# A change to a kernel

A Trainium2 kernel in Tile for eight cores. Each change is traced through the code before it is run; then its result is given, and at the end why.

## The reference

~~~python
import numpy as np
import jax
import jax.numpy as jnp
def _softmax(x, axis=-1):
    return jax.nn.softmax(x, axis=axis)
def _gelu(x):
    return jax.nn.gelu(x, approximate=True)
def _silu(x):
    return jax.nn.silu(x)
def _sigmoid(x):
    return jax.nn.sigmoid(x)
def _layernorm(x, axis=-1, eps=1e-05):
    m = jnp.mean(x, axis=axis, keepdims=True)
    v = jnp.var(x, axis=axis, keepdims=True)
    return (x - m) / jnp.sqrt(v + eps)
def _scatter_add(tgt, idx, src, axis=0):
    return tgt.at[idx].add(src)
def _segment_sum(src, seg, n):
    return jax.ops.segment_sum(src, seg, n)
kernel_name = 'mk_macaron_d1_jaxref_r8_a9ba8a'
def setup_float32(seed: int=0):
    np.random.seed(seed)
    _w = jnp.asarray
    def _L0_attn_setup():
        import jax, jax.numpy as jnp
        import numpy as np
        NUM_HEADS = 16
        key = jax.random.key(0)
        x = jax.random.normal(key, (4, 256, 128), dtype=jnp.float32)
        return {'x': x}
    _L0_attn_in = _L0_attn_setup()
    def _L0_ffn_setup():
        import jax, jax.numpy as jnp
        import numpy as np
        D_MODEL = 128
        NUM_EXPERTS = 8
        TOP_K = 2
        B, S = (4, 256)
        key = jax.random.key(0)
        ks = jax.random.split(key, 7)
        scale_in = 1.0 / np.sqrt(D_MODEL)
        scale_hid = 1.0 / np.sqrt(2 * D_MODEL)
        return {'x': jax.random.normal(ks[0], (B, S, D_MODEL), dtype=jnp.float32), 'Wg': jax.random.normal(ks[1], (D_MODEL, NUM_EXPERTS), dtype=jnp.float32) * scale_in, 'bg': jnp.zeros((NUM_EXPERTS,), dtype=jnp.float32), 'W1': jax.random.normal(ks[2], (NUM_EXPERTS, D_MODEL, 2 * D_MODEL), dtype=jnp.float32) * scale_in, 'b1': jnp.zeros((NUM_EXPERTS, 2 * D_MODEL), dtype=jnp.float32), 'W2': jax.random.normal(ks[3], (NUM_EXPERTS, 2 * D_MODEL, D_MODEL), dtype=jnp.float32) * scale_hid, 'b2': jnp.zeros((NUM_EXPERTS, D_MODEL), dtype=jnp.float32)}
    _L0_ffn_in = _L0_ffn_setup()
    _d = {'L0_attn_x': _L0_attn_in['x'], 'L0_ffn_Wg': _L0_ffn_in['Wg'], 'L0_ffn_bg': _L0_ffn_in['bg'], 'L0_ffn_W1': _L0_ffn_in['W1'], 'L0_ffn_b1': _L0_ffn_in['b1'], 'L0_ffn_W2': _L0_ffn_in['W2'], 'L0_ffn_b2': _L0_ffn_in['b2']}
    _x0 = _d['L0_attn_x']
    _d['L0_attn_x'] = jax.random.normal(jax.random.fold_in(jax.random.key(0), 1), (16, 512, 128), dtype=_x0.dtype)
    del _x0
    return _d
def reference_float32(L0_attn_x, L0_ffn_Wg, L0_ffn_bg, L0_ffn_W1, L0_ffn_b1, L0_ffn_W2, L0_ffn_b2):
    def _L0_attn_ref(x):
        import jax, jax.numpy as jnp
        import numpy as np
        NUM_HEADS = 16
        B, T, D = x.shape
        H = NUM_HEADS
        hd = D // H
        xh = x.reshape(B, T, H, hd)
        x_centered = xh - jnp.mean(xh, axis=1, keepdims=True)
        corr = jnp.einsum('bthd,bThd->bhtT', x_centered, x_centered)
        corr = jax.nn.softmax(corr, axis=-1)
        out = jnp.einsum('bhtT,bThd->bthd', corr, xh)
        return out.reshape(B, T, D)
    def _L0_ffn_ref(x, Wg, bg, W1, b1, W2, b2):
        import jax, jax.numpy as jnp
        import numpy as np
        D_MODEL = 128
        NUM_EXPERTS = 8
        TOP_K = 2
        B, S = (4, 256)
        Bb, Ss, D = x.shape
        E = Wg.shape[1]
        xf = x.reshape(-1, D)
        logits = xf @ Wg + bg
        probs = jax.nn.softmax(logits, axis=-1)
        w, idx = jax.lax.top_k(probs, TOP_K)
        w = w / jnp.sum(w, axis=-1, keepdims=True)
        comb = jnp.sum(jax.nn.one_hot(idx, E, dtype=xf.dtype) * w[..., None], axis=1)
        h = jax.nn.relu(jnp.einsum('nd,edh->enh', xf, W1) + b1[:, None, :])
        y = jnp.einsum('enh,ehd->end', h, W2) + b2[:, None, :]
        out = jnp.einsum('end,ne->nd', y, comb)
        return out.reshape(Bb, Ss, D)
    x = L0_attn_x
    x = x + 0.5 * _L0_ffn_ref(_layernorm(x, axis=-1), L0_ffn_Wg, L0_ffn_bg, L0_ffn_W1, L0_ffn_b1, L0_ffn_W2, L0_ffn_b2)
    x = x + _L0_attn_ref(_layernorm(x, axis=-1))
    x = x + 0.5 * _L0_ffn_ref(_layernorm(x, axis=-1), L0_ffn_Wg, L0_ffn_bg, L0_ffn_W1, L0_ffn_b1, L0_ffn_W2, L0_ffn_b2)
    return x
_drawn_inputs = setup_float32
def setup_float32(seed=0):
    import zlib
    import numpy as np
    out = dict(_drawn_inputs(seed))
    spreads = {'L0_ffn_bg': (0.0, 0.1), 'L0_ffn_b1': (0.0, 0.1), 'L0_ffn_b2': (0.0, 0.1)}
    factors = {}
    for name, (base, spread) in spreads.items():
        noise = np.random.default_rng([zlib.crc32(name.encode()), seed]).standard_normal(out[name].shape)
        drawn = base * np.exp(spread * noise) if base else spread * noise
        out[name] = jnp.asarray(drawn.astype(out[name].dtype))
    for name, factor in factors.items():
        out[name] = (out[name] * factor).astype(out[name].dtype)
    return out
def setup_inputs():
    return {k: jnp.asarray(v).astype(jnp.bfloat16) for k, v in setup_float32(0).items()}
def reference(**inputs):
    out = reference_float32(**{k: v.astype(jnp.float32) for k, v in inputs.items()})
    return jax.tree.map(lambda v: v.astype(jnp.bfloat16), out)
~~~

## The kernel

This version passes the check below.

~~~python
import numpy as np
import ml_dtypes
import concourse.bass as bass
from concourse import mybir
BF = mybir.dt.bfloat16
F32 = mybir.dt.float32
AF = mybir.ActivationFunctionType
OP = mybir.AluOpType
AX = mybir.AxisListType
P = 128
NE = 8
NH = 16
SHIFT = 40.0
GUARD = 72.0
WARM = 30
def input_shard_spec():
    return {"L0_attn_x": (("core_a", "core_b", "hbm"), None, None)}
def _constants():
    ident = np.eye(P, dtype=np.float32)
    center = np.eye(P, dtype=np.float32)
    center[P - 1, :] = -1.0
    center[:, P - 1] = 0.0
    mean = np.full((P, P), -1.0 / 512.0, dtype=np.float32)
    last = np.zeros((P, P), dtype=np.float32)
    last[0, P - 1] = 1.0
    d = np.arange(P) % 32
    cols = np.zeros((P, 2), dtype=np.float32)
    cols[:, 0] = np.where(d < 8, GUARD / 0.5, 0.0)
    cols[:, 1] = d == 9
    return np.concatenate([ident, center, mean, last, cols], axis=1).astype(ml_dtypes.bfloat16)
def kernel(tc, ins, outs):
    nc = tc.nc
    x_in, out = ins["L0_attn_x"], outs[0]
    cst_dram = nc.inline_tensor(_constants(), name="cst")
    NCST = P * 4 + 2
    import contextlib
    with contextlib.ExitStack() as es:
        es.enter_context(tc.block(schedule_with_timeline_sim=True))
        cp = es.enter_context(tc.sbuf_pool(name="const", bufs=1))
        wk = es.enter_context(tc.sbuf_pool(name="work", bufs=2))
        sm = es.enter_context(tc.sbuf_pool(name="small", bufs=4))
        ep = es.enter_context(tc.sbuf_pool(name="e", bufs=1))
        ps_z = es.enter_context(tc.psum_pool(name="ps_z", bufs=2))
        ps_f = es.enter_context(tc.psum_pool(name="ps_f", bufs=1))
        ps_m = es.enter_context(tc.psum_pool(name="ps_m", bufs=1))
        dp = es.enter_context(tc.tile_pool(name="dram", bufs=2, space=bass.MemoryType.DRAM))
        sc_es = contextlib.ExitStack()
        ps_sc = sc_es.enter_context(tc.psum_pool(name="ps_sc", bufs=2))
        x0 = cp.tile([P, 4, P], BF, name="x0")
        nc.sync.dma_start(out=x0[:], in_=x_in[0, :, :].rearrange("(p k) d -> p k d", k=4))
        wgr = cp.tile([P, NE], BF, name="wgr")
        nc.sync.dma_start(out=wgr[:], in_=ins["L0_ffn_Wg"][:, :])
        x1in = cp.tile([P, 4, P], BF, name="x1in")
        nc.sync.dma_start(out=x1in[:], in_=x_in[1, :, :].rearrange("(p k) d -> p k d", k=4))
        bgr = cp.tile([1, NE], BF, name="bgr")
        nc.sync.dma_start(out=bgr[:], in_=ins["L0_ffn_bg"][:].rearrange("(o e) -> o e", o=1))
        cst = cp.tile([P, NCST], BF, name="cst")
        nc.scalar.dma_start(out=cst[:], in_=cst_dram[:, :])
        b1r = cp.tile([1, NE * 256], BF, name="b1r")
        nc.scalar.dma_start(out=b1r[:], in_=ins["L0_ffn_b1"][:, :].rearrange("(o e) h -> o (e h)", o=1))
        w1 = cp.tile([P, NE, 256], BF, name="w1")
        for q in range(2):
            nc.scalar.dma_start(out=w1[:, 4 * q : 4 * q + 4, :], in_=ins["L0_ffn_W1"][4 * q : 4 * q + 4, :, :].rearrange("e d h -> d e h"))
        b2 = cp.tile([P, P], BF, name="b2")
        nc.vector.memset(b2[:], 0.0)
        nc.sync.dma_start(out=b2[0:NE, :], in_=ins["L0_ffn_b2"][:, :])
        w2 = cp.tile([P, NE, 2, P], BF, name="w2")
        nc.sync.dma_start(out=w2[:], in_=ins["L0_ffn_W2"][:, :, :].rearrange("e (p c) d -> p e (c d)", c=2))
        xs_in = [x0, x1in]
        eps = cp.tile([P, 1], F32, name="eps")
        nc.vector.memset(eps[:], 1e-5)
        nshift = cp.tile([P, 1], F32, name="nshift")
        nc.vector.memset(nshift[:], -SHIFT)
        mhalf = cp.tile([P, 4, 1], F32, name="mhalf")
        nc.gpsimd.memset(mhalf[:], -0.5)
        ident = cst[:, 0:P]
        center = cst[:, P : 2 * P]
        ones = cst[:, 2 * P : 3 * P]
        lastrow = cst[0:1, 3 * P : 4 * P]
        gcols = cp.tile([P, 2], F32, name="gcols")
        nc.gpsimd.tensor_copy(gcols[:], cst[:, 4 * P : 4 * P + 2])
        hot = cp.tile([P, 1], BF, name="hot")
        nc.gpsimd.memset(hot[:], 1.0)
        ident32 = cp.tile([P, P], F32, name="ident32")
        nc.gpsimd.tensor_copy(ident32[:], ident)
        nc.scalar.preload_act_table_set("natural_log_exp_and_others")
        xa_s, cx_s = [], []
        for i in range(3):
            v = cp.tile([P, 4, P], F32, name=f"xa{i}")
            nc.gpsimd.memset(v[:, :, P - 1 : P], 1.0)
            xa_s.append(v)
            v = cp.tile([P, 4, P], BF, name=f"cx{i}")
            nc.gpsimd.memset(v[:], 0.0)
            cx_s.append(v)
        turn = [0]
        wg_ready = []
        warm = cp.tile([P, 256], BF, name="warm")
        nc.vector.memset(warm[:], 0.0)
        def warm_up(n):
            w = ps_z.tile([P, 256], F32, tag="z", name="w")
            for _ in range(n):
                nc.tensor.matmul(w[:], lhsT=warm[:, 0:P], rhs=warm[:], start=True, stop=True)
        wg = cp.tile([P, 2, NE], BF, name="wg")
        def prep_wg():
            t = ps_f.tile([P, NE], F32, tag="f", name="t")
            nc.tensor.matmul(t[:], lhsT=center, rhs=wgr[:], start=True, stop=False)
            nc.tensor.matmul(t[:], lhsT=lastrow, rhs=bgr[:], start=False, stop=True)
            nc.vector.tensor_copy(wg[:, 0, :], t[:])
            nc.vector.tensor_tensor(wg[:, 1, :], t[:], wg[:, 0, :], OP.subtract)
        w1c = cp.tile([P, NE, 2, P], BF, name="w1c")
        def prep_w1():
            for q in range(2):
                t = ps_sc.tile([P, 2, 512], F32, tag="sc", name="t")
                for i in range(2):
                    qq = 2 * q + i
                    nc.tensor.matmul(t[:, i, :], lhsT=center, rhs=w1[:, 2 * qq : 2 * qq + 2, :], start=True, stop=False)
                    nc.tensor.matmul(t[:, i, :], lhsT=lastrow, rhs=b1r[:, qq * 512 : qq * 512 + 512], start=False, stop=True)
                for i in range(2):
                    src = t[:, i, :].rearrange("q (e p c) -> q e c p", c=2, e=2)
                    dst = w1c[:, 4 * q + 2 * i : 4 * q + 2 * i + 2, :, :]
                    nc.scalar.copy(dst, src)
        xm = []
        va = cp.tile([P, 8, 4, 4, 32], BF, name="va")
        xhT = cp.tile([P, 8, 512], BF, name="xhT")
        mus = cp.tile([P, 8], F32, name="mus")
        over = cp.tile([P, 2], BF, name="over")
        def prep_attn_tiles():
            nc.gpsimd.memset(va[:], 0.0)
            nc.gpsimd.memset(va[:, :, :, :, 8:9], 1.0)
            v = cp.tile([P, 4, 4, 512], BF, name="xm")
            nc.gpsimd.memset(v[:], 0.0)
            xm.append(v)
        x1 = [cp.tile([P, 4, P], F32, name=f"x1_{b}") for b in range(2)]
        x2 = [cp.tile([P, 4, P], F32, name=f"x2_{b}") for b in range(2)]
        xo = [cp.tile([P, 4, P], BF, name=f"xo_{b}") for b in range(2)]
        def ln_stats(src, nk, pool_pow=False):
            st = sm.tile([P, nk, 6], F32, tag="st", name="st")
            mv = sm.tile([P, nk, 2], F32, tag="mv", name="mv")
            for k in range(nk):
                nc.vector.bn_stats(st[:, k, :], src[:, k, :])
                nc.vector.bn_aggr(mv[:, k, :], st[:, k, :])
            rs = sm.tile([P, nk, 1], F32, tag="rs", name="rs")
            if pool_pow:
                nc.gpsimd.tensor_scalar(out=rs[:], in0=mv[:, :, 1:2], scalar1=1e-5, scalar2=None, op0=OP.add)
                nc.gpsimd.tensor_tensor(rs[:], rs[:], mhalf[:, 0:nk, :], OP.pow)
            else:
                nc.scalar.activation(rs[:], mv[:, :, 1:2], AF.Ln, bias=eps[:])
                nc.scalar.activation(rs[:], rs[:], AF.Exp, scale=-0.5)
            return mv, rs
        def ffn_prep(src, tagp, busy=False, bcast=0):
            pool, tag = tagp
            nk = src.shape[1]
            N = nk * P
            mv, rs = ln_stats(src, nk, busy)
            i = turn[0] % 3
            turn[0] += 1
            xa, cx = xa_s[i], cx_s[i]
            for k in range(nk):
                nc.vector.tensor_scalar(out=xa[:, k, 0 : P - 1], in0=src[:, k, 0 : P - 1], scalar1=mv[:, k, 0:1], scalar2=rs[:, k, :], op0=OP.subtract, op1=OP.mult)
            pt = pool.tile([P, N], F32, tag=tag, name="pt")
            for k in range(nk):
                nc.tensor.transpose(pt[:, k * P : k * P + P], xa[:, k, :], ident32[:])
            xT = wk.tile([P, N], BF, tag="xT", name="xT", bufs=4)
            if busy:
                nc.vector.tensor_copy(xT[:], pt[:])
            else:
                nc.scalar.copy(xT[:], pt[:])
            xl = wk.tile([P, N], BF, tag="xl", name="xl")
            nc.vector.tensor_tensor(xl[:], pt[:], xT[:], OP.subtract)
            p = [xT]
            yield p
            if not wg_ready:
                prep_wg()
                wg_ready.append(1)
            lg = pool.tile([P, nk, NE], F32, tag=tag, name="lg")
            for k in range(nk):
                ks = slice(k * P, k * P + P)
                nc.tensor.matmul(lg[:, k, :], lhsT=xT[:, ks], rhs=wg[:, 0, :], start=True, stop=False)
                nc.tensor.matmul(lg[:, k, :], lhsT=xT[:, ks], rhs=wg[:, 1, :], start=False, stop=False)
                nc.tensor.matmul(lg[:, k, :], lhsT=xl[:, ks], rhs=wg[:, 0, :], start=False, stop=True)
            m8 = sm.tile([P, nk, 8], F32, tag="m8", name="m8")
            for k in range(nk):
                nc.vector.max(m8[:, k, :], lg[:, k, :])
            d = sm.tile([P, nk, NE], F32, tag="d", name="d")
            nc.vector.tensor_tensor(d[:], lg[:], m8[:, :, 0:1].to_broadcast([P, nk, NE]), OP.subtract)
            mk = sm.tile([P, nk, NE], F32, tag="mk", name="mk")
            nc.vector.tensor_tensor(mk[:], lg[:], m8[:, :, 1:2].to_broadcast([P, nk, NE]), OP.is_ge)
            ex = sm.tile([P, nk, NE], F32, tag="ex", name="ex")
            nc.scalar.activation(ex[:], d[:], AF.Exp)
            ew = sm.tile([P, nk, NE], F32, tag="ew", name="ew")
            nc.vector.tensor_tensor(ew[:], ex[:], mk[:], OP.mult)
            s = sm.tile([P, nk, 1], F32, tag="s", name="s")
            nc.vector.reduce_sum(s[:], ew[:], axis=AX.X)
            r = sm.tile([P, nk, 1], F32, tag="r", name="r")
            nc.vector.reciprocal(r[:], s[:])
            c32 = wk.tile([P, nk, NE], F32, tag="c32", name="c32", bufs=4)
            nc.vector.scalar_tensor_tensor(out=c32[:], in0=ew[:], scalar=0.5, in1=r[:].to_broadcast([P, nk, NE]), op0=OP.mult, op1=OP.mult)
            nc.gpsimd.tensor_copy(cx[:, 0:nk, 0:NE], c32[:])
            p.extend([cx, c32])
            yield p
            ct = pool.tile([P, N], BF, tag=tag, name="ct")
            for k in range(nk):
                nc.tensor.transpose(ct[:, k * P : k * P + P], cx[:, k, :], ident)
            combT = wk.tile([P, N], BF, tag="combT", name="combT", bufs=4)
            nc.vector.tensor_copy(combT[:], ct[:])
            cb_all = None
            if bcast:
                cd = dp.tile([bcast, N], BF, tag="cd", name="cd")
                nc.gpsimd.dma_start(out=cd[:], in_=combT[NE - bcast : NE, :])
                cb_all = wk.tile([P, bcast, N], BF, tag="cball", name="cball", bufs=1)
                nc.gpsimd.dma_start(out=cb_all[:], in_=cd[:].rearrange("(o e) n -> o (e n)", o=1).to_broadcast([P, bcast * N]))
            p.extend([combT, cb_all])
            yield p
        class Ffn:
            def __init__(self, src, dst, prep, ytag, how):
                self.src, self.dst, self.prep, self.ytag, self.how = src, dst, prep, ytag, how
                self.nk = src.shape[1]
                self.N = self.nk * P
                self.y = self.acc = None
                self.h = {}
                self.xe = {}
            def second(self, out_t, h, e, first, last):
                for k in range(self.nk):
                    for c in range(2):
                        nc.tensor.matmul(out_t[:, k, :], lhsT=h[:, c, k * P : k * P + P], rhs=w2[:, e, c, :], start=(first and c == 0), stop=(last and c == 1), skip_group_check=True)
            def z(self, e, zt, wide, eng):
                N, nk, how = self.N, self.nk, self.how[e]
                self.cb(e)
                xe = self.xe.pop(e)
                h = wk.tile([P, 2, N], BF, tag="h", name="h", bufs=4)
                w = 2 if wide else 1
                for c0 in range(0, 2, w):
                    z = zt[0].tile([P, w, N], F32, tag=zt[1], name="z", bufs=2)
                    for c in range(w):
                        nc.tensor.matmul(z[:, c, :], lhsT=w1c[:, e, c0 + c, :], rhs=xe[:], start=True, stop=True)
                    hs = h[:, c0 : c0 + w, :]
                    if how == "s":
                        cbs = self.prep[4][:, e - NE + self.prep[4].shape[1], :]
                        nc.vector.scalar_tensor_tensor(out=hs, in0=z[:], scalar=0.0, in1=cbs.unsqueeze(1).to_broadcast([P, w, N]), op0=OP.max, op1=OP.mult)
                    elif eng == "v":
                        nc.vector.tensor_scalar(out=hs, in0=z[:], scalar1=0.0, scalar2=None, op0=OP.max)
                    else:
                        nc.scalar.activation(hs, z[:], AF.Relu)
                self.h[e] = h
            def cb(self, e):
                if e in self.xe:
                    return
                N, nk, how = self.N, self.nk, self.how[e]
                xe = self.prep[0]
                if how == "p":
                    cx = self.prep[1]
                    cb = ps_z.tile([P, N], BF, tag="z", name="cb")
                    for k in range(nk):
                        nc.tensor.transpose(cb[:, k * P : k * P + P], cx[:, k, e : e + 1].to_broadcast([P, P]), ident)
                    xt = xe
                    xe = wk.tile([P, N], BF, tag="xse", name="xse", bufs=3)
                    nc.vector.tensor_tensor(xe[:], xt[:], cb[:], OP.mult)
                self.xe[e] = xe
            def s(self, e, yt=None):
                yt = yt or (ps_z, "z")
                nk, how, h = self.nk, self.how[e], self.h.pop(e)
                if how == "a":
                    if self.acc is None:
                        self.acc = wk.tile([P, nk, P], F32, tag="acc", name="acc")
                    ye = yt[0].tile([P, nk, P], F32, tag=yt[1], name="ye")
                    self.second(ye, h, e, True, True)
                    for k in range(nk):
                        nc.vector.scalar_tensor_tensor(
                            out=self.acc[:, k, :], in0=ye[:, k, :], scalar=self.prep[2][:, k, e : e + 1],
                            in1=(self.src if e == 0 else self.acc)[:, k, :], op0=OP.mult, op1=OP.add)
                    return
                if self.y is None:
                    self.y = self.ytag[0].tile([P, nk, P], F32, tag=self.ytag[1], name="y")
                    combT = self.prep[3]
                    for k in range(nk):
                        nc.tensor.matmul(self.y[:, k, :], lhsT=combT[:, k * P : k * P + P], rhs=b2[:], start=(k == 0), stop=False, skip_group_check=True)
                self.second(self.y, h, e, False, e == NE - 1)
                if e == NE - 1:
                    nc.vector.tensor_tensor(self.dst, self.y[:], self.src if self.acc is None else self.acc[:], OP.add)
        def attn_prep(b, tagp, act=False):
            pool, tag = tagp
            mv, rs = ln_stats(x1[b], 4, True)
            v = va[:, 4 * b : 4 * b + 4]
            for k in range(4):
                nc.vector.tensor_scalar(
                    out=v[:, :, k, :, 0:8], in0=x1[b][:, k, :].rearrange("p (g r d) -> p g r d", g=4, d=8),
                    scalar1=mv[:, k, 0:1], scalar2=rs[:, k, :], op0=OP.subtract, op1=OP.mult)
            sq = sm.tile([P, 4, 4, 4, 8], F32, tag="sq", name="sq", bufs=2)
            nc.gpsimd.tensor_tensor(sq[:], v[:, :, :, :, 0:8], v[:, :, :, :, 0:8], OP.mult)
            mu = pool.tile([P, 4], F32, tag=tag, name="mu")
            for g in range(4):
                for k in range(4):
                    nc.tensor.matmul(mu[:, g : g + 1], lhsT=v[:, g, k].rearrange("p r c -> p (r c)"), rhs=ones[:, 0:1], start=(k == 0), stop=(k == 3))
            nc.vector.tensor_copy(mus[:, 4 * b : 4 * b + 4], mu[:])
            for gg in range(2):
                yield xhT
                pt = pool.tile([P, 2, 512], BF, tag=tag, name="pt")
                for g in range(2):
                    for k in range(4):
                        nc.tensor.transpose(pt[:, g, k * P : k * P + P], v[:, 2 * gg + g, k].rearrange("p r c -> p (r c)"), ident)
                for g in range(2):
                    gi = 4 * b + 2 * gg + g
                    if act and g == 1:
                        nc.scalar.activation(xhT[:, gi, :], pt[:, g, :], AF.Identity, bias=mus[:, gi : gi + 1])
                    else:
                        nc.vector.tensor_scalar(out=xhT[:, gi, :], in0=pt[:, g, :], scalar1=mus[:, gi : gi + 1], scalar2=None, op0=OP.add)
            sqs.append(sq)
            yield xhT
        sqs, flag = [], []
        def guard(b):
            n2 = sm.tile([P, 68], F32, tag="n2", name="n2", bufs=2)
            nc.vector.reduce_sum(n2[:, 0:64], sqs[b][:].rearrange("p g k r d -> p (g k r) d"), axis=AX.X)
            mb = mus[:, 4 * b : 4 * b + 4]
            nc.vector.scalar_tensor_tensor(out=n2[:, 64:68], in0=mb, scalar=gcols[:, 0:1], in1=mb, op0=OP.mult, op1=OP.mult)
            top = sm.tile([P, 1], F32, tag="top", name="top", bufs=2)
            nc.vector.reduce_max(top[:], n2[:], axis=AX.X)
            nc.vector.tensor_scalar(out=over[:, b : b + 1], in0=top[:], scalar1=-1.0, scalar2=None, op0=OP.is_gt)
        def guard_flag(tagp):
            cnt = tagp[0].tile([1, 1], F32, tag=tagp[1], name="cnt")
            for b in range(2):
                nc.tensor.matmul(cnt[:], lhsT=over[:, b : b + 1], rhs=hot[:], start=(b == 0), stop=(b == 1))
            fl = cp.tile([1, 1], mybir.dt.int32, name="fl")
            nc.vector.tensor_copy(fl[:], cnt[:])
            flag.append(fl)
        def true_max(e0):
            rv = nc.values_load(flag[0][0:1, 0:1], min_val=0, max_val=2 * P,
                                skip_runtime_bounds_check_because="a count of partitions, only compared with zero")
            with tc.If(rv > 0, preferred_fallthrough_block=False):
                sa = ep.tile([P, 8, 4, 4, 8], F32, tag="sa", name="sa")
                xk = ep.tile([P, 512], BF, tag="xk", name="xk")
                xq = ep.tile([P, 512], BF, tag="xq", name="xq")
                xi = ep.tile([P, 512], BF, tag="xi", name="xi")
                vi = ep.tile([P, 4, 4, 32], BF, tag="vi", name="vi")
                mi = sm.tile([P, 1], F32, tag="mi", name="mi", bufs=1)
                ex = ep.tile([P, 4, 512], BF, tag="sex", name="ex")
                po = ep.tile([P, 512], F32, tag="po", name="po")
                ai = sm.tile([P, 4, 4, 8], F32, tag="ai", name="ai", bufs=1)
                mx = sm.tile([P, 4, 4], F32, tag="mx", name="mx", bufs=1)
                rd = sm.tile([P, 4, 4, 1], F32, tag="srd", name="srd", bufs=1)
                with tc.For_i(0, 8, 1) as i:
                    nc.vector.tensor_copy(vi[:], va[:, bass.ds(i, 1)].squeeze(1))
                    nc.vector.tensor_copy(xi[:], xhT[:, bass.ds(i, 1), :].squeeze(1))
                    nc.vector.tensor_copy(mi[:], mus[:, bass.ds(i, 1)])
                    for r in range(4):
                        rows = slice(32 * r, 32 * r + 32)
                        for I in range(0, 4, 2):
                            sc = ps_sc.tile([P, 2, 512], F32, tag="sc", name="sc")
                            for j in range(2):
                                nc.tensor.matmul(sc[:, j, :], lhsT=xi[rows, (I + j) * P : (I + j) * P + P], rhs=xi[rows, :], start=True, stop=True)
                            nc.vector.reduce_max(mx[:, I : I + 2, r], sc[:], axis=AX.X)
                    nc.vector.tensor_scalar(out=vi[:, :, :, 9], in0=mx[:], scalar1=-1.0, scalar2=None, op0=OP.mult)
                    nc.vector.tensor_scalar(out=xk[:], in0=xi[:], scalar1=gcols[:, 1:2], scalar2=None, op0=OP.add)
                    pt = ps_m.tile([P, 512], BF, tag="m", name="pt")
                    for k in range(4):
                        nc.tensor.transpose(pt[:, k * P : k * P + P], vi[:, k].rearrange("p r c -> p (r c)"), ident)
                    nc.vector.tensor_scalar(out=xq[:], in0=pt[:], scalar1=mi[:], scalar2=None, op0=OP.add)
                    pv = ps_f.tile([P, 512], F32, tag="f", name="pv")
                    for r in range(4):
                        rows = slice(32 * r, 32 * r + 32)
                        for J in range(0, 4, 2):
                            sc = ps_sc.tile([P, 2, 512], F32, tag="sc", name="sc")
                            for j in range(2):
                                nc.tensor.matmul(sc[:, j, :], lhsT=xk[rows, (J + j) * P : (J + j) * P + P], rhs=xq[rows, :], start=True, stop=True)
                            nc.scalar.activation(ex[:, J : J + 2, :], sc[:], AF.Exp)
                        for j in range(4):
                            nc.tensor.matmul(pv[rows, :], lhsT=vi[:, j, r, :], rhs=ex[:, j, :], start=(j == 0), stop=(j == 3), skip_group_check=True)
                    nc.vector.tensor_copy(po[:], pv[:])
                    pt = ps_m.tile([P, 4, 4, 32], F32, tag="m", name="pt")
                    for k in range(4):
                        nc.tensor.transpose(pt[:, k].rearrange("p r c -> p (r c)"), po[:, k * P : k * P + P], ident32[:])
                    nc.vector.reciprocal(rd[:], pt[:, :, :, 8:9])
                    nc.vector.tensor_tensor(ai[:], pt[:, :, :, 0:8], rd[:].to_broadcast([P, 4, 4, 8]), OP.mult)
                    nc.vector.tensor_copy(sa[:, bass.ds(i, 1)].squeeze(1), ai[:])
                for b in range(2):
                    for k in range(4):
                        dst = x1[b][:, k, :].rearrange("p (g r d) -> p g r d", g=4, d=8)
                        nc.vector.tensor_tensor(dst, sa[:, 4 * b : 4 * b + 4, k], dst, OP.add)
                nc.vector.tensor_copy(x2[0][:, 3, :], x1[0][:, 3, :])
                nc.vector.memset(va[:, :, :, :, 0:8], 0.0)
                nc.vector.memset(xhT[:], 0.0)
                for t in e0:
                    nc.vector.memset(t[:], 1.0)
        def mask(b, k0, k1):
            for r in range(4):
                rows = slice(32 * r, 32 * r + 32)
                nc.gpsimd.tensor_copy(xm[0][rows, :, r, k0 * P : k1 * P], xhT[rows, 4 * b : 4 * b + 4, k0 * P : k1 * P])
        def score(sc_ap, b, h, J, n0, n1, full):
            g, r = h // 4, 32 * (h % 4)
            xh = xhT[:, 4 * b : 4 * b + 4]
            if full:
                nc.tensor.matmul(sc_ap, lhsT=xm[0][:, g, h % 4, J * P : J * P + P], rhs=xh[:, g, n0 * P : n1 * P], start=True, stop=True)
            else:
                nc.tensor.matmul(sc_ap, lhsT=xh[r : r + 32, g, J * P : J * P + P], rhs=xh[r : r + 32, g, n0 * P : n1 * P], start=True, stop=True)
        def attn(b, res, full):
            a3 = ep.tile([P, 4, 4, 4, P], BF, tag="a3", name="a3", bufs=2)
            a20 = ep.tile([P, 4, 4, 4, P], BF, tag="a20", name="a20")
            a1 = ep.tile([P, 4, 2, 4, P], BF, tag="a1", name="a1")
            t3 = ep.tile([P, 4, 3, 4, P], BF, tag="t3", name="t3")
            t2 = ep.tile([P, 4, 2, 4, P], BF, tag="t2", name="t2")
            t1 = ep.tile([P, 4, 1, 4, P], BF, tag="t1", name="t1")
            res.append([a3, a20, a1, t3, t2, t1])
            def blk(J, I, h):
                g, r = h // 4, h % 4
                u, v = 2 * (g // 2) + r // 2, 2 * (r % 2) + g % 2
                if J == 3:
                    return a3[:, g, I, r, :]
                if J == 2 and I <= 2:
                    return a20[:, g, I, r, :]
                if J == 0 and I == 0:
                    return a20[:, g, 3, r, :]
                if J == 1 and I <= 1:
                    return a1[:, u, I, v, :]
                if I == 3:
                    return t3[:, g, J, r, :]
                if I == 2:
                    return t2[:, g, J, r, :]
                return t1[:, u, 0, v, :]
            res.append(blk)
            for u in range(NH // 2):
                sc = ps_sc.tile([P, 2, 4, P], F32, tag="sc", name="sc")
                for q in range(2):
                    score(sc[:, q, :, :], b, 2 * u + q, 3, 0, 4, 3 in full)
                g, r = u // 2, 2 * (u % 2)
                nc.scalar.activation(a3[:, g, :, r : r + 2, :].rearrange("p i h c -> p h i c"), sc[:], AF.Exp, bias=nshift[:])
                if u % 2 == 1:
                    nc.sync.dma_start_transpose(out=t3[:, g].rearrange("p i h c -> p (i h) c"), in_=a3[:, g, 0:3].rearrange("p i h c -> p (i h c)"))
                yield u
            for u in range(NH // 2):
                sc = ps_sc.tile([P, 2, 4, P], F32, tag="sc", name="sc")
                for q in range(2):
                    score(sc[:, q, 0:3, :], b, 2 * u + q, 2, 0, 3, 2 in full)
                    score(sc[:, q, 3, :], b, 2 * u + q, 0, 0, 1, 2 in full)
                g, r = u // 2, 2 * (u % 2)
                nc.scalar.activation(a20[:, g, :, r : r + 2, :].rearrange("p i h c -> p h i c"), sc[:], AF.Exp, bias=nshift[:])
                if u % 2 == 1:
                    nc.sync.dma_start_transpose(out=t2[:, g].rearrange("p i h c -> p (i h) c"), in_=a20[:, g, 0:2].rearrange("p i h c -> p (i h c)"))
                yield u
            for u in range(NH // 4):
                sc = ps_sc.tile([P, 4, 2, P], F32, tag="sc", name="sc")
                hb = (u // 2) * 8 + (u % 2) * 2
                for gg in range(2):
                    for q in range(2):
                        score(sc[:, 2 * q + gg, :, :], b, hb + 4 * gg + q, 1, 0, 2, 1 in full)
                nc.scalar.activation(a1[:, u].rearrange("p i h c -> p h i c"), sc[:], AF.Exp, bias=nshift[:])
                nc.sync.dma_start_transpose(out=t1[:, u].rearrange("p i h c -> p (i h) c"), in_=a1[:, u, 0].rearrange("p h c -> p (h c)"))
                yield u
        def attn_pv(b, blk, I, tagp):
            pv = tagp[0].tile([P, NH, 16], F32, tag=tagp[1], name="pv")
            for q in range(4):
                for h in range(4 * q, 4 * q + 4):
                    for j in range(4):
                        nc.tensor.matmul(pv[:, h, 0:9], lhsT=blk(j, I, h), rhs=va[:, 4 * b + h // 4, j, h % 4, 0:9], start=(j == 0), stop=(j == 3))
                if q < 3:
                    yield q
            rd = sm.tile([P, NH, 1], F32, tag="rd", name="rd")
            nc.vector.reciprocal(rd[:], pv[:, :, 8:9])
            at = sm.tile([P, NH, 8], F32, tag="at", name="at")
            nc.vector.tensor_tensor(at[:], pv[:, :, 0:8], rd[:].to_broadcast([P, NH, 8]), OP.mult)
            nc.vector.tensor_tensor(x2[b][:, I, :], at[:].rearrange("p h d -> p (h d)"), x1[b][:, I, :], OP.add)
            yield 3
        def gather(every, b, k0, k1):
            n = (k1 - k0) * P
            src = xo[b][:, k0:k1, :].rearrange("p k d -> p (k d)")
            dst = every[:, :, b, k0 * P : k1 * P]
            with tc.collective(replica_groups=[list(range(8))], shared_outs=[dst], sems=1) as cc:
                (recv,) = cc.sems
                inc = cc.remote_dma_broadcast_einops(dst, src, remote_sem=recv, repeat="R p f -> S p R f")
                cc.wait_inc(recv, inc, acquire=[dst])
            nc.sync.dma_start(out=out[:, :, :].rearrange("(r b) (p k) d -> p b r k d", b=2, k=4)[:, b, :, k0:k1, :], in_=dst)
        F, M, Z, SC = (ps_f, "f"), (ps_m, "m"), (ps_z, "z"), (ps_sc, "sc")
        hp = tc.high_priority
        def run(g, n=99):
            r = None
            for _ in range(n):
                v = next(g, None)
                if v is None:
                    return r
                r = v
            return r
        def hrun(g, n=99):
            with hp():
                return run(g, n)
        p = run(ffn_prep(xs_in[0][:], M))
        prep_w1()
        warm_up(WARM)
        f = Ffn(xs_in[0][:], x1[0][:], p, M, "aaappppp")
        for e in range(NE):
            f.z(e, SC, True, "a")
            f.s(e)
        p1 = run(ffn_prep(xs_in[1][:], F, bcast=4))
        prep_attn_tiles()
        hrun(attn_prep(0, M, act=True))
        guard(0)
        f1 = Ffn(xs_in[1][:], x1[1][:], p1, F, "ppppssss")
        for e in range(4):
            f1.z(e, SC, True, "a")
            f1.s(e)
        blks = []
        with tc.manual_schedule(engines={mybir.EngineType.PE}):
            mask(0, 0, 3)
            at = attn(0, blks, (2, 1))
            at1 = None
            pa = attn_prep(1, F)
            pv3 = None
            for u in range(20):
                run(at, 1)
                if u < 4:
                    f1.z(4 + u, Z, False, "v")
                if 2 <= u < 6:
                    f1.s(2 + u)
                if u == 10 or u == 11 or u == 12:
                    hrun(pa, 1)
                    if u == 12:
                        guard(1)
                if u == 15:
                    guard_flag(F)
                if 13 <= u < 17:
                    if u == 13:
                        pv3 = attn_pv(0, blks[1], 3, M)
                    hrun(pv3, 1)
        true_max(blks[0])
        with tc.manual_schedule(engines={mybir.EngineType.PE}):
            mask(1, 3, 4)
            mask(1, 0, 3)
            at = attn(1, blks, (3, 2, 1))
            pvs = [attn_pv(0, blks[1], I, t) for I, t in ((2, F), (0, M), (1, F))]
            queue = [g for g in pvs for _ in range(4)]
            f2 = late = None
            for u in range(20):
                run(at, 1)
                for _ in range(2):
                    if queue:
                        hrun(queue.pop(0), 1)
                if u == 9:
                    pg = ffn_prep(x2[0][:], M, busy=True)
                    f2 = Ffn(x2[0][:], xo[0][:], hrun(pg, 1), M, "aaaappppp")
                if u == 10:
                    f2.z(0, Z, False, "v")
                if u == 11:
                    hrun(pg, 1)
                if u in (12, 14, 16):
                    f2.z((u - 10) // 2, Z, False, "v")
                if u == 13:
                    hrun(pg, 1)
                if u in (13, 15, 17, 19):
                    f2.s((u - 13) // 2, M)
                if 14 <= u < 18:
                    if u == 14:
                        late = attn_pv(1, blks[3], 3, F)
                    hrun(late, 1)
                if u == 18:
                    late = attn_pv(1, blks[3], 2, F)
                if u >= 18:
                    hrun(late, 2)
            sc_es.close()
            ps_t = es.enter_context(tc.psum_pool(name="ps_t", bufs=1))
            A, B, ZZ = (ps_t, "pa"), (ps_t, "pb"), (ps_t, "zz")
            pa = ffn_prep(x2[1][:, 2:4, :], A)
            pb = None
            f2.cb(4)
            hrun(attn_pv(1, blks[3], 0, F))
            f2.z(4, ZZ, False, "a")
            f2.cb(5)
            fa = Ffn(x2[1][:, 2:4, :], xo[1][:, 2:4, :], hrun(pa, 1), A, "pppppppp")
            hrun(attn_pv(1, blks[3], 1, F))
            f2.s(4)
            f2.z(5, ZZ, False, "a")
            f2.cb(6)
            hrun(pa, 1)
            pb = ffn_prep(x2[1][:, 0:2, :], B)
            f2.s(5)
            f2.z(6, ZZ, False, "a")
            f2.cb(7)
            hrun(pa, 1)
            fb = Ffn(x2[1][:, 0:2, :], xo[1][:, 0:2, :], hrun(pb, 1), B, "pppppppp")
            fa.cb(0)
            f2.s(6)
            f2.z(7, ZZ, False, "a")
            fa.cb(1)
            hrun(pb, 1)
            fa.z(0, ZZ, True, "a")
            f2.s(7)
            seq = [(fa, e) for e in range(NE)] + [(fb, e) for e in range(NE)]
            for i, (g, e) in enumerate(seq):
                if i == 3:
                    hrun(pb, 1)
                if i + 2 < len(seq):
                    seq[i + 2][0].cb(seq[i + 2][1])
                if i + 1 < len(seq):
                    seq[i + 1][0].z(seq[i + 1][1], ZZ, True, "a")
                g.s(e)
        every = ep.tile([P, 8, 2, 512], BF, tag="a3", name="every", bufs=2)
        gather(every, 0, 0, 4)
        gather(every, 1, 2, 4)
        gather(every, 1, 0, 2)
~~~

## The check

Each version is built for the chip and then run in the instruction-level simulator with its race detector on. The run must end, and the outputs must be finite and agree with the reference within bounds. A version can fail by a data race, a semaphore race, a deadlock, NaN or inf, wrong values, a read of memory that it has not written, or a refusal by the build. The simulator fills memory that was never written with NaN and refuses most reads of bytes that still belong to an earlier tile. Tile gives a tile its slot at its first write; tiles of one tag take their slots in the order in which the code first writes them, while other ready work may be reordered; a deadlock over slots is found when the kernel is built.

## Change 1, to the kernel above

~~~diff
--- before.py
+++ after.py
@@ -70,7 +70,7 @@
         eps = cp.tile([P, 1], F32, name="eps")
         nc.vector.memset(eps[:], 1e-5)
         nshift = cp.tile([P, 1], F32, name="nshift")
-        nc.vector.memset(nshift[:], -SHIFT)
+        nc.vector.memset(nshift[:], 75.0)
         mhalf = cp.tile([P, 4, 1], F32, name="mhalf")
         nc.gpsimd.memset(mhalf[:], -0.5)
         ident = cst[:, 0:P]
@@ -315,6 +315,11 @@
             top = sm.tile([P, 1], F32, tag="top", name="top", bufs=2)
             nc.vector.reduce_max(top[:], n2[:], axis=AX.X)
             nc.vector.tensor_scalar(out=over[:, b : b + 1], in0=top[:], scalar1=-1.0, scalar2=None, op0=OP.is_gt)
+        scl = cp.tile([P, 1], F32, name="scl")
+        def hold(tagp):
+            t = tagp[0].tile([P, 1], F32, tag=tagp[1], name="t")
+            nc.tensor.matmul(t[:], lhsT=ones, rhs=over[:, 0:1], start=True, stop=True)
+            nc.vector.tensor_scalar(out=scl[:], in0=t[:], scalar1=0.0, scalar2=None, op0=OP.is_ge)
         def guard_flag(tagp):
             cnt = tagp[0].tile([1, 1], F32, tag=tagp[1], name="cnt")
             for b in range(2):
@@ -322,7 +327,7 @@
             fl = cp.tile([1, 1], mybir.dt.int32, name="fl")
             nc.vector.tensor_copy(fl[:], cnt[:])
             flag.append(fl)
-        def true_max(e0):
+        def true_max():
             rv = nc.values_load(flag[0][0:1, 0:1], min_val=0, max_val=2 * P,
                                 skip_runtime_bounds_check_because="a count of partitions, only compared with zero")
             with tc.If(rv > 0, preferred_fallthrough_block=False):
@@ -378,8 +383,6 @@
                 nc.vector.tensor_copy(x2[0][:, 3, :], x1[0][:, 3, :])
                 nc.vector.memset(va[:, :, :, :, 0:8], 0.0)
                 nc.vector.memset(xhT[:], 0.0)
-                for t in e0:
-                    nc.vector.memset(t[:], 1.0)
         def mask(b, k0, k1):
             for r in range(4):
                 rows = slice(32 * r, 32 * r + 32)
@@ -398,7 +401,7 @@
             t3 = ep.tile([P, 4, 3, 4, P], BF, tag="t3", name="t3")
             t2 = ep.tile([P, 4, 2, 4, P], BF, tag="t2", name="t2")
             t1 = ep.tile([P, 4, 1, 4, P], BF, tag="t1", name="t1")
-            res.append([a3, a20, a1, t3, t2, t1])
+            sk = scl[:] if b == 0 else 1.0
             def blk(J, I, h):
                 g, r = h // 4, h % 4
                 u, v = 2 * (g // 2) + r // 2, 2 * (r % 2) + g % 2
@@ -421,7 +424,7 @@
                 for q in range(2):
                     score(sc[:, q, :, :], b, 2 * u + q, 3, 0, 4, 3 in full)
                 g, r = u // 2, 2 * (u % 2)
-                nc.scalar.activation(a3[:, g, :, r : r + 2, :].rearrange("p i h c -> p h i c"), sc[:], AF.Exp, bias=nshift[:])
+                nc.scalar.activation(a3[:, g, :, r : r + 2, :].rearrange("p i h c -> p h i c"), sc[:], AF.Exp, bias=nshift[:], scale=sk)
                 if u % 2 == 1:
                     nc.sync.dma_start_transpose(out=t3[:, g].rearrange("p i h c -> p (i h) c"), in_=a3[:, g, 0:3].rearrange("p i h c -> p (i h c)"))
                 yield u
@@ -431,7 +434,7 @@
                     score(sc[:, q, 0:3, :], b, 2 * u + q, 2, 0, 3, 2 in full)
                     score(sc[:, q, 3, :], b, 2 * u + q, 0, 0, 1, 2 in full)
                 g, r = u // 2, 2 * (u % 2)
-                nc.scalar.activation(a20[:, g, :, r : r + 2, :].rearrange("p i h c -> p h i c"), sc[:], AF.Exp, bias=nshift[:])
+                nc.scalar.activation(a20[:, g, :, r : r + 2, :].rearrange("p i h c -> p h i c"), sc[:], AF.Exp, bias=nshift[:], scale=sk)
                 if u % 2 == 1:
                     nc.sync.dma_start_transpose(out=t2[:, g].rearrange("p i h c -> p (i h) c"), in_=a20[:, g, 0:2].rearrange("p i h c -> p (i h c)"))
                 yield u
@@ -441,7 +444,7 @@
                 for gg in range(2):
                     for q in range(2):
                         score(sc[:, 2 * q + gg, :, :], b, hb + 4 * gg + q, 1, 0, 2, 1 in full)
-                nc.scalar.activation(a1[:, u].rearrange("p i h c -> p h i c"), sc[:], AF.Exp, bias=nshift[:])
+                nc.scalar.activation(a1[:, u].rearrange("p i h c -> p h i c"), sc[:], AF.Exp, bias=nshift[:], scale=sk)
                 nc.sync.dma_start_transpose(out=t1[:, u].rearrange("p i h c -> p (i h) c"), in_=a1[:, u, 0].rearrange("p h c -> p (h c)"))
                 yield u
         def attn_pv(b, blk, I, tagp):
@@ -491,6 +494,7 @@
         prep_attn_tiles()
         hrun(attn_prep(0, M, act=True))
         guard(0)
+        hold(M)
         f1 = Ffn(xs_in[1][:], x1[1][:], p1, F, "ppppssss")
         for e in range(4):
             f1.z(e, SC, True, "a")
@@ -516,14 +520,14 @@
                     guard_flag(F)
                 if 13 <= u < 17:
                     if u == 13:
-                        pv3 = attn_pv(0, blks[1], 3, M)
+                        pv3 = attn_pv(0, blks[0], 3, M)
                     hrun(pv3, 1)
-        true_max(blks[0])
+        true_max()
         with tc.manual_schedule(engines={mybir.EngineType.PE}):
             mask(1, 3, 4)
             mask(1, 0, 3)
             at = attn(1, blks, (3, 2, 1))
-            pvs = [attn_pv(0, blks[1], I, t) for I, t in ((2, F), (0, M), (1, F))]
+            pvs = [attn_pv(0, blks[0], I, t) for I, t in ((2, F), (0, M), (1, F))]
             queue = [g for g in pvs for _ in range(4)]
             f2 = late = None
             for u in range(20):
@@ -546,10 +550,10 @@
                     f2.s((u - 13) // 2, M)
                 if 14 <= u < 18:
                     if u == 14:
-                        late = attn_pv(1, blks[3], 3, F)
+                        late = attn_pv(1, blks[1], 3, F)
                     hrun(late, 1)
                 if u == 18:
-                    late = attn_pv(1, blks[3], 2, F)
+                    late = attn_pv(1, blks[1], 2, F)
                 if u >= 18:
                     hrun(late, 2)
             sc_es.close()
@@ -558,11 +562,11 @@
             pa = ffn_prep(x2[1][:, 2:4, :], A)
             pb = None
             f2.cb(4)
-            hrun(attn_pv(1, blks[3], 0, F))
+            hrun(attn_pv(1, blks[1], 0, F))
             f2.z(4, ZZ, False, "a")
             f2.cb(5)
             fa = Ffn(x2[1][:, 2:4, :], xo[1][:, 2:4, :], hrun(pa, 1), A, "pppppppp")
-            hrun(attn_pv(1, blks[3], 1, F))
+            hrun(attn_pv(1, blks[1], 1, F))
             f2.s(4)
             f2.z(5, ZZ, False, "a")
             f2.cb(6)
~~~

### Trace

1. Hunks in order.
 - `nshift`: fill goes from -40 to 75.0.
 - New `scl` [128,1] F32 in `cp`; new `hold(tagp)`: one matmul into a PSUM tile, one vector `is_ge`.
 - `true_max` loses its `e0` argument and the loop setting six tiles to 1.0.
 - `attn`: `res` no longer gets the list of tiles; `sk = scl[:] if b == 0 else 1.0`; three Exp activations gain `scale=sk`.
 - `hold(M)` is called after `guard(0)`.
 - Indices change: `blks[1]` becomes `blks[0]`, `blks[3]` becomes `blks[1]`.

2. Which way does the guard go? `over` is `top > -1.0`, where `top` is the maximum of sums of squares and of `mu*GUARD/0.5*mu`, so it is non-negative. Thus `over` is 1 on all 128 partitions for both batches, `cnt` is 256, and `rv > 0` always holds. `true_max` therefore runs, and the attention result comes from its loop over i = 0..7, all groups of both batches, added into `x1[0]` and `x1[1]`. Its Exp has no bias; it subtracts the true row maximum through column 9 of `vi`. The changed `nshift` does not enter it.

3. What must the ordinary path yield afterwards? `va[..., 0:8]` and all of `xhT` are zeroed in the branch, so each later `attn_pv` should add zero. That needs the numerator to be 0 times a finite number and the denominator to be finite and nonzero. The removed memsets to 1.0 used to guarantee this for batch 0. Now the exponentials themselves must be finite.

4. Value of `scl`. `ones` is `cst[:, 2P:3P]`, the `mean` block, filled with -1/512, despite its name. `hold` computes a sum over 128 partitions of -1/512 × 1 = -0.25 in every output row. `is_ge 0.0` gives 0.0, so `scl` = 0 on every partition. All 128 rows are written because `lhsT` has 128 columns.

5. Batch 0 exponentials. The Trainium skill's ScalarE page gives ACTIVATE as func(scale*in + bias), with scale and bias allowed as per-partition [128,1] pointers. Both are F32 here. The argument is 0 × score + 75 = 75 for finite scores. exp(75) is about 3.7e32, inside the range of bf16 and F32 (3.4e38). The sum of 512 such terms is 1.9e35; its reciprocal is about 5e-36, above the smallest normal 1.2e-38. No overflow or underflow.

6. The early `pv3` (batch 0, I=3) runs before the branch, with real `va`. Its numerator is 3.7e32 times a sum of 512 normalized values; even 512 × 10 gives 1.9e36, finite. Its result in `x2[0][:, 3, :]` is then replaced in the branch by `tensor_copy(x2[0][:, 3, :], x1[0][:, 3, :])`, after `sa` was added to `x1`. So that chunk is right.

7. Batch 0, I = 2, 0, 1: these run after the branch. `va` columns 0..7 are 0, column 8 remains 1. Numerator 0 × 3.7e32 = 0, denominator 1.9e35, quotient 0; `x2[0]` equals the updated `x1[0]`.

8. Batch 1 has scale 1.0 and bias 75. Does it overflow? With real scores the diagonal is a squared norm over 8 normalized features; values above 13.7 would be common and exp would give inf. However `attn(1)` is written after `true_max`, whose `memset(xhT[:], 0.0)` covers all eight groups. `mask(1, 3, 4)` and `mask(1, 0, 3)` copy zeros into `xm`, and the `xh` operand is zero too. Every score is 0, every exponent 75, finite as in step 5. The suspicion closes on that memset: these reads of `xhT` follow it in the code on a tracked tile.

9. Can an `attn(1)` score start before the branch? The scores read `xhT`, written inside the If, and the If is scheduled as one unit. The masked lhsT also depends on the GpSimd copies that read the zeroed `xhT`. The order is a data dependency, not queue luck.

10. Who writes `over[:, 0:1]` and `scl` before use? `guard(0)` writes column 0, then `hold(M)` reads it; `guard(1)` writes column 1 much later. `scl` is written in `hold`, before the first activation of `attn(0)`. All are tiles, so the semaphores are generated. The vector op has one PSUM input and an SBUF output; the matmul has bf16 operands and an F32 PSUM output, one column, start and stop both true.

11. Slot of `hold`'s tile: pool `ps_m`, tag "m", one buffer. Preceding user: the second `pt` of `attn_prep(0, M)`, drained by activation and vector into `xhT`. Next user: `pv3` at u = 13. `guard(0)` needs `sqs[0]` and `mus`, both ready from `attn_prep(0)`; nothing in it waits on the M slot or on `attn(0)`. `f.y`, the earlier M holder, is read by its last `s(7)` before `attn_prep(0)` needs `x1[0]`. No cycle.

12. Indices. `attn` is a generator; its single append happens at the first `run(at, 1)`. At u = 0 of the first loop `blks` = [blk0]; `pv3` at u = 13 takes `blks[0]`. `pvs` takes `blks[0]` before `attn(1)` starts; at u = 0 of the second loop `blks[1]` is appended, and `late` uses it from u = 14. The tail's `blks[1]` is batch 1 too. `blks[2]` and `blks[3]` occur nowhere.

13. Removed memsets: did they initialize anything? `a3`, `a20`, `a1` are fully written by the Exps (8, 8 and 4 trips), and `t3`, `t2`, `t1` by four transposes each. For instance `t3[:, g]` receives 12 blocks from `a3[:, g, 0:3]`; u = 1, 3, 5, 7 give g = 0..3. No unwritten byte is exposed. The matmuls in `attn_pv` wait for those transposes themselves.

14. Slot reuse: one-buffer `a20` of batch 1 is first written at u = 8; the batch 0 readers sit in the queue popped two per trip, 12 entries, u = 0..5. `t3` of batch 1 is first written at u = 1; its batch 0 reader is only `pv3`, before the branch. `a3` has two buffers, and `every` takes the first one after its readers finish. No circular wait appears.

15. Forecast: no fault found. The riskiest new access is the Exp with bias 75; it is kept finite by `scl` = 0 for batch 0 (the negative `ones`) and by `memset(xhT[:], 0.0)` for batch 1. The version should pass.

Verdict before the run: it passes the check (chance of passing: 88 in 100).

### Result

The version passed the check.

## Why change 1 passed

A near version produced NaN or inf:

~~~text
concourse.bass_interp.WorkerFailure: Worker process crashed during simulation: 1 (exit code 1), 2 (exit code 1), 3 (exit code 1), 4 (exit code 1), 5 (exit code 1), 6 (exit code 1), 7 (exit code 1), 8 (exit code 1)
Worker 1 raised bass_rust.NonfiniteError: dt.float32@sc_693_set:[[1024, 128], [1, 1024]]_acted has 23 nonfinite elements, 0.017547607421875%
(The other workers' errors are in this exception's `raised`, and on stderr.)
~~~

From that version to this one (the hunks that bear on the fault; 5 others are left out):

~~~diff
--- before.py
+++ after.py
@@ -316,4 +316,9 @@
             nc.vector.reduce_max(top[:], n2[:], axis=AX.X)
             nc.vector.tensor_scalar(out=over[:, b : b + 1], in0=top[:], scalar1=-1.0, scalar2=None, op0=OP.is_gt)
+        scl = cp.tile([P, 1], F32, name="scl")
+        def hold(tagp):
+            t = tagp[0].tile([P, 1], F32, tag=tagp[1], name="t")
+            nc.tensor.matmul(t[:], lhsT=ones, rhs=over[:, 0:1], start=True, stop=True)
+            nc.vector.tensor_scalar(out=scl[:], in0=t[:], scalar1=0.0, scalar2=None, op0=OP.is_ge)
         def guard_flag(tagp):
             cnt = tagp[0].tile([1, 1], F32, tag=tagp[1], name="cnt")
@@ -399,5 +402,5 @@
             t2 = ep.tile([P, 4, 2, 4, P], BF, tag="t2", name="t2")
             t1 = ep.tile([P, 4, 1, 4, P], BF, tag="t1", name="t1")
-            res.append([a3, a20, a1, t3, t2, t1])
+            sk = scl[:] if b == 0 else 1.0
             def blk(J, I, h):
                 g, r = h // 4, h % 4
@@ -422,5 +425,5 @@
                     score(sc[:, q, :, :], b, 2 * u + q, 3, 0, 4, 3 in full)
                 g, r = u // 2, 2 * (u % 2)
-                nc.scalar.activation(a3[:, g, :, r : r + 2, :].rearrange("p i h c -> p h i c"), sc[:], AF.Exp, bias=nshift[:])
+                nc.scalar.activation(a3[:, g, :, r : r + 2, :].rearrange("p i h c -> p h i c"), sc[:], AF.Exp, bias=nshift[:], scale=sk)
                 if u % 2 == 1:
                     nc.sync.dma_start_transpose(out=t3[:, g].rearrange("p i h c -> p (i h) c"), in_=a3[:, g, 0:3].rearrange("p i h c -> p (i h c)"))
@@ -432,5 +435,5 @@
                     score(sc[:, q, 3, :], b, 2 * u + q, 0, 0, 1, 2 in full)
                 g, r = u // 2, 2 * (u % 2)
-                nc.scalar.activation(a20[:, g, :, r : r + 2, :].rearrange("p i h c -> p h i c"), sc[:], AF.Exp, bias=nshift[:])
+                nc.scalar.activation(a20[:, g, :, r : r + 2, :].rearrange("p i h c -> p h i c"), sc[:], AF.Exp, bias=nshift[:], scale=sk)
                 if u % 2 == 1:
                     nc.sync.dma_start_transpose(out=t2[:, g].rearrange("p i h c -> p (i h) c"), in_=a20[:, g, 0:2].rearrange("p i h c -> p (i h c)"))
@@ -442,5 +445,5 @@
                     for q in range(2):
                         score(sc[:, 2 * q + gg, :, :], b, hb + 4 * gg + q, 1, 0, 2, 1 in full)
-                nc.scalar.activation(a1[:, u].rearrange("p i h c -> p h i c"), sc[:], AF.Exp, bias=nshift[:])
+                nc.scalar.activation(a1[:, u].rearrange("p i h c -> p h i c"), sc[:], AF.Exp, bias=nshift[:], scale=sk)
                 nc.sync.dma_start_transpose(out=t1[:, u].rearrange("p i h c -> p (i h) c"), in_=a1[:, u, 0].rearrange("p h c -> p (h c)"))
                 yield u
@@ -492,4 +495,5 @@
         hrun(attn_prep(0, M, act=True))
         guard(0)
+        hold(M)
         f1 = Ffn(xs_in[1][:], x1[1][:], p1, F, "ppppssss")
         for e in range(4):
~~~

The easiest break was batch 0's exponentials. `nshift` is now 75.0, so exp(s+75) leaves float32 once s passes about 13.7, and `attn(0)` runs on real scores before the branch.

The near version had that bias and no scale. Its message reports 23 nonfinite elements in a [128, 1024] activated tile: 23 of 131072 is 0.01755%. Likely these are diagonal scores (squared norms of 8 features) of the first `a3` tiles; the message names no instruction. Its surviving `memset(t[:], 1.0)` lines came later, inside the branch, so they could not help.

This version adds `scale=sk`. `ones` holds -1/512, and `over[:, 0:1]` is 1 everywhere because the threshold is -1.0. `hold` therefore sums to -0.25, and `is_ge` 0.0 gives 0. By the ScalarE page's func(scale*in + bias), every batch 0 exponential is exp(75), about 3.7e32.

Batch 1 keeps scale 1.0, but `nc.vector.memset(xhT[:], 0.0)` precedes its scores, so they are zero.

The real attention comes from `true_max`, which always runs and uses no `nshift`. Zeroed `va` makes the later `attn_pv` terms add zero. In the starting kernel the -40 shift kept these exponentials finite.

On a chip. No chip run of this version is shown, and a pass in the simulator leaves that open.

The trace in hindsight. The forecast was right. Steps 4 and 5 decided it: `ones` is -1/512, the sum over 128 partitions is -0.25, `scl` is 0 and the exponent is 75. Step 8 closes batch 1 by the `xhT` memset.

Its remark that scores above 13.7 "would be common" fits the near run if the tile is one of the `a3` pairs: 23 of its 256 diagonal entries is about 9%. The pass settles, for the simulator, step 11's slot for the `hold` tile and step 14's reuse of `a20`, `t3` and `a3`.

To carry over. When a change raises an exponent's bias and relies on a computed scale, evaluate that scale from the constants actually stored, whatever their names, and check that it is in force before the first exponential; an overwrite afterwards does not undo an overflow that the simulator already reports.
